# A change to a kernel

A Trainium2 kernel in Tile. Each change is traced through the code before it is run; then its result is given, and at the end why.

## The inputs

From the reference program:

~~~python
kernel_name = 'mk_gps_d2_gnn_r16_37ac4c'
~~~

The reference program's inputs, by name, type and shape:

~~~text
x: float32 [3125, 256]
src: int32 [103125]
dst: int32 [103125]
edge_type_8: int32 [103125]
L0_gnn_theta_w: float32 [256, 256]
L0_gnn_theta_b: float32 [256]
L0_gnn_phi_w: float32 [256, 256]
L0_gnn_phi_b: float32 [256]
L0_mix_W_qkv: float32 [256, 768]
L0_mix_b_qkv: float32 [768]
L0_mix_W_out: float32 [256, 256]
L0_mix_b_out: float32 [256]
L0_ffn_Wr: float32 [256, 8]
L0_ffn_br: float32 [8]
L0_ffn_W1: float32 [8, 256, 512]
L0_ffn_b1: float32 [8, 512]
L0_ffn_W2: float32 [8, 512, 256]
L0_ffn_b2: float32 [8, 256]
L0_ffn_gamma: float32 [256]
L0_ffn_beta: float32 [256]
L1_gnn_basis: float32 [4, 256, 256]
L1_gnn_comp: float32 [8, 4]
L1_gnn_loop_w: float32 [256, 256]
L1_gnn_h_bias: float32 [256]
L1_gnn_ln_gamma: float32 [256]
L1_gnn_ln_beta: float32 [256]
L1_mix_W_qkv: float32 [256, 384]
L1_mix_W_out: float32 [128, 256]
L1_mix_b_out: float32 [256]
L1_ffn_gamma: float32 [256]
L1_ffn_beta: float32 [256]
L1_ffn_Wr: float32 [256, 8]
L1_ffn_br: float32 [8]
L1_ffn_W1: float32 [8, 256, 512]
L1_ffn_b1: float32 [8, 512]
L1_ffn_W2: float32 [8, 512, 256]
L1_ffn_b2: float32 [8, 256]
~~~

## The kernel

This version passes the check below. Parts that the changes do not touch are left out, as marked.

~~~python
import math
from collections import deque
from contextlib import ExitStack
import concourse.bass as bass
import concourse.tile as tile
from concourse import mybir
from concourse.bass import ds
from concourse.masks import make_identity
from concourse._compat import with_exitstack
F32 = mybir.dt.float32
BF16 = mybir.dt.bfloat16
I32 = mybir.dt.int32
# ... lines 13 to 15 left out
PSUM = bass.MemoryType.PSUM
DRAM = bass.MemoryType.DRAM
P = 128
D = 256
# ... lines 20 to 50 left out
GROUPS1 = tuple(range(b, a) for a, b in zip(CUTS1, CUTS1[1:]))
GROUPS1 = GROUPS1[2:4] + GROUPS1[:2] + GROUPS1[4:]
# ... lines 53 to 58 left out
    n = STEPS[t]
    for made in range(1, NT):
        p = made / NT
        if P * sum(math.comb(n, i) * p**i * (1 - p) ** (n - i) for i in range(k + 1)) <= RARE:
            return made
    return NT
NEEDS = {t: [tables_needed(t, k) for k in range(STEPS[t])] for t in EARLY}
SOON = {t: sum(k < NT for k in NEEDS[t]) for t in EARLY}
SOONEST = max(SOON.values())
def rows(t):
    return LAST if t == NT - 1 else P
def chunks(n, most):
# ... lines 71 to 76 stand in the diff
    V, S, G, PE = nc.vector, nc.scalar, nc.gpsimd, nc.tensor
    dram = ctx.enter_context(tc.tile_pool(name="dram", bufs=1, space=DRAM))
# ... lines 79 to 87 stand in the diff
    ntab = dram.tile([NPAD, D + W + 1], F32, name="ntab")
    x = keep.tile([P, NT, D], F32, name="x")
    xT = keep.tile([P, 2, NPAD], F32, name="xT")
    ident = keep.tile([P, P], F32, name="ident")
    make_identity(nc, ident)
    ones = keep.tile([P, P], F32, name="ones")
    V.memset(ones, 1.0)
    ones_row = ones[0:1, :]
    upto = keep.tile([P, P], F32, name="upto")
    G.affine_select(out=upto, in_=ones, compare_op=ALU.is_ge, fill=0.0, base=0, pattern=[[1, P]], channel_multiplier=-1)
    io128 = keep.tile([P, P], BF16, name="io128")
    G.iota(io128, pattern=[[1, P]], base=0, channel_multiplier=0, allow_small_or_imprecise_dtypes=True)
# ... lines 100 to 105 left out
    before = keep.tile([P, NX, NX], F32, name="before")
    G.iota(before, pattern=[[1, NX], [-1, NX]], base=0, channel_multiplier=0, allow_small_or_imprecise_dtypes=True)
    V.tensor_scalar(before, before, 0.0, None, op0=ALU.is_gt)
    def row_load(name, ap, n, pool):
        t = pool.tile([1, n], F32, name=name)
        S.dma_start(t, ap.rearrange("(o n) -> o n", o=1))
        return t
# ... lines 113 to 116 left out
    def mat_load(name, ap, pool, n, eng=None):
        k = ap.shape[0] // P
# ... lines 119 to 123 left out
        V.bn_stats(out=st, in_=src)
        V.bn_aggr(out=mv, in_=st)
# ... lines 126 to 136 left out
    def to_xT(t, src):
        pt = ps_tr.tile([P, 2, P], F32, name="pt")
# ... lines 139 to 147 left out
    def gather(dst, table, idx):
        G.indirect_dma_start(
            out=dst, out_offset=None, in_=table, in_offset=bass.IndirectOffsetOnAxis(ap=idx, axis=0)
        )
    def top2(lg, nt, pool):
        gt = pool.tile([P, nt, NX, NX], F32, name="t2_gt")
# ... lines 154 to 157 left out
        V.tensor_tensor(gt, other, mine, op=ALU.is_gt)
        V.tensor_tensor(eq, other, mine, op=ALU.is_equal)
        V.tensor_tensor(eq, eq, before[:, None, :, :].to_broadcast(sh), op=ALU.mult)
        V.tensor_tensor(gt, gt, eq, op=ALU.add)
        rank = pool.tile([P, nt, NX], F32, name="t2_rank")
        V.reduce_sum(rank, gt, axis=AX.X)
        mx = pool.tile([P, nt, 1], F32, name="t2_mx")
        V.reduce_max(mx, lg, axis=AX.X)
        w = pool.tile([P, nt, NX], F32, name="t2_w")
        V.tensor_tensor(w, lg, mx.to_broadcast([P, nt, NX]), op=ALU.subtract)
        S.activation(w, w, AF.Exp)
        sel = pool.tile([P, nt, NX], F32, name="t2_sel")
        V.tensor_scalar(sel, rank, 1.5, None, op0=ALU.is_lt)
        V.tensor_tensor(w, w, sel, op=ALU.mult)
        sm = pool.tile([P, nt, 1], F32, name="t2_sum")
        V.reduce_sum(sm, w, axis=AX.X)
        V.reciprocal(sm, sm)
        V.tensor_tensor(w, w, sm.to_broadcast([P, nt, NX]), op=ALU.mult)
# ... lines 176 to 178 left out
        V.reduce_max(mx, src, axis=AX.X)
        V.tensor_scalar(dst, src, mx, None, op0=ALU.subtract)
# ... lines 181 to 183 left out
        V.tensor_scalar(dst, dst, sm, None, op0=ALU.mult)
    def gather_at(dst, table, idx):
        G.indirect_dma_start(
            out=dst, out_offset=None, in_=table, in_offset=bass.IndirectOffsetOnAxis(ap=idx, axis=1)
        )
    def scatter(table, idx, src):
        G.indirect_dma_start(
            out=table, out_offset=bass.IndirectOffsetOnAxis(ap=idx, axis=0), in_=src, in_offset=None
        )
    def general():
        gctx = ExitStack()
        gk = gctx.enter_context(tc.tile_pool(name="gk", bufs=1))
# ... lines 196 to 230 left out
        def starts_of(dst_tile, ep, evp):
# ... lines 232 to 239 left out
            ph = ps_acc.tile([P, NT], F32, name="ph", tag="acc1")
# ... lines 241 to 266 left out
            pc = ps_mm.tile([P, 512], F32, name="mm")
            PE.matmul(pc[:, :NT], upto, cnt, start=True, stop=True)
            ptot = ps_mm.tile([P, 512], F32, name="mm")
# ... lines 270 to 272 left out
            run = evp.tile([P, NT], F32, name="run")
            V.tensor_tensor_scan(run, ones[:, :NT], tot, 0.0, ALU.mult, ALU.add)
            st = evp.tile([P, NT], F32, name="st")
            V.tensor_tensor(st, run, tot, op=ALU.subtract)
# ... lines 277 to 279 left out
        def sort_edges(dst_i):
# ... lines 281 to 284 left out
            with tc.tile_pool(name="srt", bufs=1) as sp:
                with tc.tile_pool(name="srt_h", bufs=1) as ep:
# ... lines 287 to 292 left out
                with tc.For_i(0, EPAD, P) as e0:
# ... lines 294 to 299 left out
                    pr = ps_tr.tile([P, 2, P], F32, name="pt")
                    PE.transpose(pr[:, 0, :], df.to_broadcast([P, P]), ident)
                    same = sp.tile([P, P], F32, name="same")
# ... lines 303 to 330 left out
        def edge_pass(gp, table, idx, scal, op0, op1, fill):
            hv = hist.rearrange("(p t) d -> p t d", t=TE)
            prev = None
            for g in range(NG):
                gt = gp.tile([P, GK, D], F32, name="gt")
                for k in range(GK):
                    gather(gt[:, k, :], table, idx[:, g * GK + k : g * GK + k + 1])
                for k in range(GK):
                    s = g * GK + k
                    if s:
                        V.scalar_tensor_tensor(gt[:, k, :], prev, scal[:, s : s + 1], gt[:, k, :], op0=op0, op1=op1)
                    prev = gt[:, k, :]
                nc.sync.dma_start(hv[:, g * GK : (g + 1) * GK, :], gt)
                for f in fill.get(g, ()):
                    f()
            return prev
        def carry_over(last, ctl, op0, op1, neut):
            pt = ps_tr.tile([P, 2, P], F32, name="pt")
# ... lines 349 to 353 left out
            pb = ps_tr.tile([P, 2, P], F32, name="pt")
# ... lines 355 to 360 left out
        with ExitStack() as l0x:
            l0w = l0x.enter_context(tc.tile_pool(name="l0w", bufs=1))
            th_T = mat_load("th_T", a["th_T"], l0w, D)
            b_gnn = row_load("b_gnn", a["th_b"], D, l0w)
            b_phi = row_load("b_phi", a["ph_b"], D, l0w)
            V.tensor_tensor(b_gnn, b_gnn, b_phi, op=ALU.add)
            w_qkv = mat_load("w_qkv", a["m0_qkv"], l0w, 3 * D)
            b_qkv = row_load("b_qkv", a["m0_bqkv"], 3 * D, l0w)
            w_vT = mat_load("w_vT", a["m0_vT"], l0w, D)
            w_o = mat_load("w_o", a["m0_out"], l0w, D)
            b_mix = row_load("b_mix", a["m0_bout"], D, l0w)
            b_v = l0w.tile([P, 2], F32, name="b_v")
            S.dma_start(b_v, a["m0_bqkv"][2 * D :].rearrange("(c p) -> p c", p=P))
            with tc.tile_pool(name="e0", bufs=1) as e0p:
# ... lines 375 to 385 left out
                pl_ = ps_tr.tile([P, 2, P], F32, name="pt")
# ... lines 387 to 392 left out
                def node_index():
                    with tc.tile_pool(name="nix", bufs=1) as ep:
# ... lines 395 to 404 left out
                        for name, v in (("c_last", le), ("c_first", st)):
# ... lines 406 to 410 left out
                            chunk_of.append(r)
# ... lines 412 to 416 left out
                pkv = ps_acc.tile([P, 2, D], F32, name="pkv", tag="acc2")
                pnk = [None]
                def mix_tile(t):
                    if t == 0:
                        pnk[0] = ps_acc.tile([P, D], F32, name="pnk", tag="acc1")
                    r = rows(t)
                    pq = ps_mm.tile([P, 512], F32, name="mm")
                    tok_mm(pq, w_qkv[:, :, :512], t, stop=False)
                    PE.matmul(pq, ones_row, b_qkv[:, :512], start=False, stop=True)
                    pvv = ps_mm.tile([P, 512], F32, name="mm")
# ... lines 427 to 448 left out
                    pt = ps_tr.tile([P, 2, P], F32, name="pt")
# ... lines 450 to 461 left out
                u_mix = l0w.tile([P, 2, D], F32, name="u_mix")
                w_vo = l0w.tile([P, 2, D], F32, name="w_vo")
                def mix_weights():
                    for m in range(2):
                        pw = ps_mm.tile([P, 512], F32, name="mm")
# ... lines 467 to 471 left out
                    pr = ps_mm.tile([P, 512], F32, name="mm")
# ... lines 473 to 486 left out
                        pu = ps_mm.tile([P, 512], F32, name="mm")
# ... lines 488 to 493 left out
                for t in range(NT):
                    fill.setdefault(1 + t, []).append(lambda t=t: mix_tile(t))
                fill.setdefault(30, []).append(node_index)
                with tc.tile_pool(name="m0", bufs=2) as m0, tc.tile_pool(name="gp0", bufs=2) as gp:
                    last = edge_pass(gp, bg_rows[:], src_i, pen, ALU.min, ALU.max, fill)
                    carry_over(last, c_pen, ALU.min, ALU.max, 0)
            fin = l0x.enter_context(tc.tile_pool(name="fin0", bufs=3))
            pmean = ps_acc.tile([P, D], F32, name="pmean", tag="acc1")
            mv1 = gk.tile([P, NT, 2], F32, name="mv")
            rs1 = gk.tile([P, NT], F32, name="rs")
            for g in range(5):
                tiles = range(5 * g, 5 * g + 5)
                for t in tiles:
# ... lines 507 to 510 left out
                    pa = ps_mm.tile([P, 512], F32, name="mm")
                    tok_mm(pa[:, :D], th_T, t, stop=False)
                    PE.matmul(pa[:, :D], ones_row, b_gnn, start=False, stop=True)
                    pm = ps_mm.tile([P, 512], F32, name="mm")
# ... lines 515 to 525 left out
                for t in tiles:
# ... lines 527 to 529 left out
                    PE.matmul(pmean, ones[:r, :], xt_tok[:r, t, :], start=(t == 0), stop=(t == NT - 1))
        with ExitStack() as f0x:
            f0 = f0x.enter_context(tc.tile_pool(name="f0", bufs=1))
# ... lines 533 to 536 left out
            f0p = f0px.enter_context(tc.tile_pool(name="f0p", bufs=1))
# ... lines 538 to 543 left out
            S.activation(mean, pmean, AF.Copy, scale=1.0 / NN)
# ... lines 545 to 611 left out
            f0m = f0x.enter_context(tc.tile_pool(name="f0m", bufs=2))
# ... lines 613 to 620 left out
                        ph = ps_mm.tile([P, 512], F32, name="mm")
# ... lines 622 to 631 left out
                    py = ps_mm.tile([P, 512], F32, name="mm")
# ... lines 633 to 656 left out
                        ph = ps_mm.tile([P, 512], F32, name="mm")
# ... lines 658 to 660 left out
        with ExitStack() as l1x:
            l1w = l1x.enter_context(tc.tile_pool(name="l1w", bufs=1))
            w_loop = mat_load("w_loop", a["loop_w"], l1w, D)
            b_h = row_load("b_h", a["h_bias"], D, l1w)
# ... lines 665 to 669 left out
            b1o = row_load("b1o", a["m1_bout"], D, l1w)
# ... lines 671 to 673 left out
            br1 = row_load("br1", a["f1_br"], NX, l1w)
# ... lines 675 to 684 left out
            pctx = ps_acc.tile([P, P], F32, name="pctx", tag="acc2")
# ... lines 686 to 688 left out
                    pq = ps_mm.tile([P, 512], F32, name="mm")
# ... lines 690 to 701 left out
            def att_ctx(t):
                r = rows(t)
                pvv = ps_mm.tile([P, 512], F32, name="mm")
# ... lines 705 to 707 left out
                pt = ps_tr.tile([P, 2, P], F32, name="pt")
# ... lines 709 to 715 left out
                pm = ps_mm.tile([P, 512], F32, name="mm")
# ... lines 717 to 719 left out
            for g in range(7):
                fill.setdefault(1 + g, []).append(lambda g=g: att_qk(g))
            fill.setdefault(8, []).append(att_softmax)
            for t in range(NT):
                fill.setdefault(9 + t, []).append(lambda t=t: att_ctx(t))
            fill.setdefault(9 + NT, []).append(att_end)
            with tc.tile_pool(name="gp1", bufs=2) as gp:
                last = edge_pass(
                    gp, htab.rearrange("n (r d) -> (n r) d", r=NX), idx2, cont, ALU.mult, ALU.add, fill
                )
                carry_over(last, c_mul, ALU.mult, ALU.add, 1)
            fin = l1x.enter_context(tc.tile_pool(name="fin1", bufs=3))
# ... lines 732 to 743 left out
                    pa = ps_mm.tile([P, 512], F32, name="mm")
# ... lines 745 to 756 left out
                    pm = ps_mm.tile([P, 512], F32, name="mm")
# ... lines 758 to 777 left out
                    pl = ps_mm.tile([P, 512], F32, name="mm")
# ... lines 779 to 781 left out
            with tc.tile_pool(name="t2", bufs=1) as t2p:
                w_full, _ = top2(lg1, NT, t2p)
                V.tensor_copy(wf, w_full)
        with tc.tile_pool(name="f1", bufs=2) as f1:
            b2a = f1.tile([NX, D], F32, name="b2a", bufs=1)
            nc.sync.dma_start(b2a, a["f1_b2"])
            for e in range(NX):
# ... lines 789 to 792 left out
                for g in range(7):
                    tiles = range(4 * g, min(4 * g + 4, NT))
                    n = len(tiles) * P
                    if e == 0:
                        for t in tiles:
                            pt = ps_tr.tile([P, 2, P], F32, name="pt")
# ... lines 799 to 801 left out
                            pb = ps_mm.tile([P, 512], F32, name="mm")
                            PE.matmul(pb[:, :D], wT, b2a, start=True, stop=True)
                            V.tensor_tensor(x[:, t, :], x[:, t, :], pb[:, :D], op=ALU.add)
                    hT = f1.tile([P, FC, 512], F32, name="hT1")
                    for f in range(FC):
                        ph = ps_mm.tile([P, 512], F32, name="mm")
# ... lines 808 to 814 left out
                        py = ps_mm.tile([P, 512], F32, name="mm")
# ... lines 816 to 838 left out
    with ExitStack() as prx:
        prx.enter_context(
# ... lines 841 to 844 left out
        pre = prx.enter_context(tc.tile_pool(name="pre", bufs=1))
        bsp = prx.enter_context(tc.tile_pool(name="bsp", bufs=5))
# ... lines 847 to 880 left out
        for at, t in enumerate(EARLY):
# ... lines 882 to 904 left out
                pb = ps_mm.tile([P, 512], F32, name="mm")
# ... lines 906 to 935 left out
        V.tensor_scalar(half, dval, 0.5, None, op0=ALU.add)
# ... lines 937 to 986 left out
        V.tensor_scalar(real, dval, float(NN), None, op0=ALU.is_lt)
# ... lines 988 to 1015 left out
        for j in range(LT // BLOCK):
            pt = ps_tr.tile([P, 2, P], F32, name="pt")
# ... lines 1018 to 1025 left out
        V.scalar_tensor_tensor(idx2, src_i, float(NX), typ_i, op0=ALU.mult, op1=ALU.add)
# ... lines 1027 to 1032 left out
        V.tensor_tensor(w_b, w_b, th0, op=ALU.subtract)
# ... lines 1034 to 1040 left out
        pe_ = ps_mm.tile([P, 512], F32, name="mm")
# ... lines 1042 to 1048 left out
        V.tensor_tensor(dg, dg, real, op=ALU.mult)
# ... lines 1050 to 1052 left out
        V.tensor_tensor(key, key, real, op=ALU.mult)
# ... lines 1054 to 1065 left out
                pc = ps_mm.tile([P, 512], F32, name="mm")
# ... lines 1067 to 1081 left out
        V.tensor_tensor(big, dst_i, nxt_i, op=ALU.is_gt)
        V.reduce_sum(bad[:LP, 1:2], big, axis=AX.X)
        V.tensor_scalar(bad[:LP, 1:2], bad[:LP, 1:2], float(1 << 17), None, op0=ALU.mult)
        V.tensor_tensor(own_e, src_i, dst_i, op=ALU.is_equal)
        V.tensor_tensor(big, nxt_i, dst_i, op=ALU.is_gt)
# ... lines 1087 to 1094 left out
        V.tensor_tensor(cum, cum, own, op=ALU.add)
        node_table(fives[3])
        edges_leave((4,))
        V.tensor_tensor(cum, cum, hot_1, op=ALU.mult)
# ... lines 1099 to 1107 left out
        V.tensor_scalar(r_hi, r_i, 7, None, op0=ALU.logical_shift_right)
# ... lines 1109 to 1114 left out
        slot = pre.tile([P, NT], F32, name="slot")
        V.tensor_scalar(slot, rank, -1.0, float((NT - 1) * P), op0=ALU.mult, op1=ALU.add)
        V.scalar_tensor_tensor(slot, lo_f, 2.0, slot, op0=ALU.mult, op1=ALU.add)
        slots = pre.tile([P, NT, NX], F32, name="slots")
# ... lines 1119 to 1133 left out
        V.reduce_sum(steps, fits, axis=AX.X)
        more = pre.tile([P, NT], F32, name="more")
        V.tensor_scalar(more, rank, P / 2 - 0.5, float(SPILL), op0=ALU.is_lt, op1=ALU.mult)
        V.tensor_tensor(steps, steps, more, op=ALU.add)
        V.tensor_tensor(steps, dg, steps, op=ALU.is_gt)
        V.reduce_sum(bad[:, 0:1], steps, axis=AX.X)
        pc = ps_mm.tile([P, 512], F32, name="mm")
# ... lines 1141 to 1144 left out
        pi = ps_mm.tile([P, 512], F32, name="mm")
# ... lines 1146 to 1159 left out
    def fast():
        fx = ExitStack()
        ek = fx.enter_context(tc.tile_pool(name="ek", bufs=1))
        htab = dram.tile([NPAD, NX * D], F32, name="htab_f")
        otab = dram.tile([NPAD, D], F32, name="otab")
        h_rows = htab.rearrange("n (r d) -> (n r) d", r=NX)
        idx2 = ek.tile([P, NT, U], I32, name="idx2g")
        accp = fx.enter_context(tc.tile_pool(name="accp", bufs=5))
        own_i = ek.tile([P, NT], I32, name="own_i")
        soon = ek.tile([P, len(EARLY), SOONEST], I32, name="soon")
        sure = ek.tile([P, len(EARLY), SOONEST], F32, name="sure")
        V.memset(sure, 1.0)
# ... lines 1172 to 1178 stand in the diff
                accs = []
                left = sum(STEPS[t] for t in tiles)
# ... lines 1181 to 1187 stand in the diff
                    for i, (k0, k1) in enumerate(zip(cuts_, cuts_[1:])):
                        gw = gp.tile([P, 4, wide], F32, name="gt")
                        def rows_of(a, b):
                            return gw[:, k1 - b : k1 - a, :D]
                        for k in range(k0, k1):
                            dst = begun[:, 1, :] if own and k == 0 else gw[:, k1 - 1 - k, :]
                            gather(dst, table, ids[:, U - 2 - k : U - 1 - k])
                            if i and (k - k0) % 2:
                                V.tensor_tensor(ends if k == n - 1 else run, run, rows_of(k - 1, k + 1), op=op)
                        if i == 0:
                            if odd:
                                one = begun if own else rows_of(0, 2)
                                V.tensor_tensor(run[:, 0, :], one[:, 0, :], one[:, 1, :], op=op)
                                V.tensor_copy(run[:, 1, :], rows_of(k1 - 1, k1)[:, 0, :])
                            else:
                                V.tensor_tensor(run, begun if own else rows_of(0, 2), rows_of(k1 - 2, k1), op=op)
                        if seen is not None:
                            seen(t, i, k0, k1, gw)
                        if t == 0 and i == 3:
                            d = run[: P // 2, 0, :]
                            V.tensor_tensor(d, d, spill, op=op)
                        rate = min(max(sum(c for c, _ in bg) / left, pace[0]), pace[1])
                        left -= k1 - k0
                        credit = min(credit, 0.0) + rate * (k1 - k0) if bg else 0.0
                        aside()
# ... lines 1213 to 1216 left out
                    acc = accp.tile([P, D], F32, name="acc")
                    V.tensor_tensor(acc, ends[:, 0, :], ends[:, 1, :], op=op)
                    if t == NT - 1:
                        pj = ps_mm.tile([P, 512], F32, name="mm")
                        PE.matmul(pj[: P // 2, :D], ident[:, P // 2 :], acc, start=True, stop=True)
                        spill = ek.tile([P // 2, D], F32, name="spill")
                        S.copy(spill, pj[: P // 2, :D])
                    accs.append(acc)
                after(g, tiles, accs)
        xx = ExitStack()
        xtp = xx.enter_context(tc.tile_pool(name="xtp", bufs=1, side="right"))
# ... lines 1228 to 1235 left out
        pmean = [None]
        def begin():
            nonlocal f0k, f0h, f0b, w1, w2, b1, b2, w_rel, basis, gam, bet, w_first, missed, guessed, part, inside
            f0k = f0x.enter_context(tc.tile_pool(name="f0k", bufs=1, side="right"))
            f0h = f0x.enter_context(tc.tile_pool(name="f0h", bufs=2, side="right"))
            f0b = f0bx.enter_context(tc.tile_pool(name="f0b", bufs=1, side="right"))
# ... lines 1242 to 1258 left out
            pl = ps_mm.tile([P, 512], F32, name="mm")
# ... lines 1260 to 1298 left out
        def guess():
            S.copy(part, pmean[0])
            mean = f0k.tile([P, 2], F32, name="mean_a")
            S.activation(mean, pmean[0], AF.Copy, scale=1.0 / (SEEN * P))
# ... lines 1303 to 1306 left out
        def settle():
            mean = f0k.tile([P, 2], F32, name="mean_b")
            V.tensor_tensor(mean, part, pmean[0], op=ALU.add)
# ... lines 1310 to 1328 left out
                    ph = ps_mm.tile([P, 512], F32, name="mm")
# ... lines 1330 to 1337 left out
            ph = ps_mm.tile([P, 512], F32, name="mm") if ph is None else ph
# ... lines 1339 to 1351 left out
                py = pys[t] = ps_mm.tile([P, 512], F32, name="mm")
# ... lines 1353 to 1380 left out
        with ExitStack() as l0x:
            l0w = l0x.enter_context(tc.tile_pool(name="l0w", bufs=1))
# ... lines 1383 to 1385 left out
            in_last = l0w.tile([P, 1], I32, name="in_last")
            nc.sync.dma_start(in_last[P // 2 :, :], in_i[: P // 2, 0:1])
            V.tensor_copy(in_last[: P // 2, :], in_i[: P // 2, NT - 1 :])
            def ask(upto):
                for t in ORDER[asked[0] : upto]:
                    row = nrows[t] = l0w.tile([P, D + W + 1], F32, name="nrow", bufs=6)
                    gather(row, ntab[:], in_i[:, t : t + 1] if t < NT - 1 else in_last)
                asked[0] = max(asked[0], upto)
            def fetch(upto):
                ask(upto)
                for t in ORDER[fetched[0] : upto]:
                    row = nrows.pop(t)
                    has = l0w.tile([P, W], F32, name="has")
# ... lines 1399 to 1404 left out
                        V.memset(idx2[h:, t, :], PAD)
                        V.tensor_scalar(
                            idx2[h:, t, U - 1 - SPILL : U - 1], edges[h:, :SPILL], float(PAD), None, op0=ALU.add
                        )
                    S.copy(x[:, t, :], row[:, :D])
                fetched[0] = max(fetched[0], upto)
            order0 = [t for tiles in GROUPS for t in tiles]
            def rows_asked(t):
                if t not in idx1:
                    idx1[t] = l0w.tile([P, U], I32, name="idx1", bufs=3)
                    V.tensor_scalar(idx1[t], idx2[:, t, :], 3, None, op0=ALU.logical_shift_right)
# ... lines 1416 to 1421 stand in the diff
                if k0 == 0:
                    slots_of[t] = l0w.tile([P, U], F32, name="slots", bufs=2)
                V.tensor_copy(slots_of[t][:, U - 1 - k1 : U - 1 - k0], gw[:, : k1 - k0, D])
                n = order0.index(t) + 1
                if i == 2 and n < NT:
                    rows_asked(order0[n])
                if k1 == STEPS[t]:
                    idx1.pop(t)
                    e = slice(U - 1 - STEPS[t], U - 1)
                    kind = l0w.tile([P, U], I32, name="kind")
                    V.tensor_scalar(kind[:, e], idx2[:, t, e], NX - 1, None, op0=ALU.bitwise_and)
# ... lines 1433 to 1439 left out
            def all_sure():
                n = l0w.tile([P, 1], F32, name="n_sure")
                V.reduce_sum(n, sure.rearrange("p t k -> p (t k)"), axis=AX.X)
                pn = ps_mm.tile([P, 512], F32, name="mm")
# ... lines 1444 to 1448 left out
            def sorted_edges(t):
                n, m, at = STEPS[t], SOON[t], EARLY.index(t)
                full = -(-n // 8) * 8
                keys = l0w.tile([P, 32], F32, name="keys")
                best = l0w.tile([P, 32], F32, name="best")
                nums = l0w.tile([P, 32], I32, name="nums")
# ... lines 1455 to 1474 left out
            fetch(1)
            w_rt = a["f0_WrT"].rearrange("(e c p) -> p c e", c=2, p=P)
            with nc.allow_non_contiguous_dma(reason="a small matrix, turned round"):
                for c in range(2):
                    nc.sync.dma_start(wr0[:, c, :], w_rt[:, c, :])
            w_tm = l0w.tile([P, 2, 2 * D], F32, name="w_tm")
            nc.sync.dma_start(w_tm[:, :, :D], a["th_T"].rearrange("(c p) n -> p c n", p=P))
            th_T = w_tm[:, :, :D]
            w_own = mat_load("w_own", a["ph_T"], l0w, D)
            V.tensor_tensor(w_own, w_own, th_T, op=ALU.subtract)
            b_tm = l0w.tile([1, 2 * D], F32, name="b_tm")
# ... lines 1486 to 1497 stand in the diff
            S.dma_start(b_qkv[:, : 3 * D], a["m0_bqkv"].rearrange("(o n) -> o n", o=1))
            for m in range(2):
                at = slice(3 * D + m, 3 * D + m + 1)
                V.reduce_sum(w_qkv[:, :, at], w_qkv[:, :, m * D : (m + 1) * D], axis=AX.X)
                V.tensor_scalar(w_qkv[:, :, at], w_qkv[:, :, at], -1.0 / D, None, op0=ALU.mult)
                V.reduce_sum(b_qkv[:, at], b_qkv[:, m * D : (m + 1) * D], axis=AX.X)
                V.tensor_scalar(b_qkv[:, at], b_qkv[:, at], -1.0 / D, None, op0=ALU.mult)
            w_vT = mat_load("w_vT", a["m0_vT"], m0w, D)
            w_o = mat_load("w_o", a["m0_out"], m0w, D)
            b_v = m0w.tile([P, 2], F32, name="b_v")
            S.dma_start(b_v, a["m0_bqkv"][2 * D :].rearrange("(c p) -> p c", p=P))
# ... lines 1509 to 1526 left out
            pkv = ps_acc.tile([P, 2, D], F32, name="pkv", tag="acc2")
            pnk = [None]
            def mix_tile(t):
                if t == 0:
                    pnk[0] = ps_acc.tile([P, D], F32, name="pnk", tag="acc1")
                r = rows(t)
                pq = ps_mm.tile([P, 512], F32, name="mm")
                tok_mm(pq, w_qkv[:, :, :512], t, stop=False)
                PE.matmul(pq, ones_row, b_qkv[:, :512], start=False, stop=True)
                pvv = ps_mm.tile([P, 512], F32, name="mm")
# ... lines 1537 to 1566 left out
                pt = ps_tr.tile([P, 2, P], F32, name="pt")
# ... lines 1568 to 1570 left out
            u_mix = l0w.tile([P, 2, D], F32, name="u_mix")
            w_vo = w_tm[:, :, D:]
            def mix_weights():
                pw = ps_mm.tile([P, 512], F32, name="mm")
# ... lines 1575 to 1580 left out
                pr = ps_mm.tile([P, 512], F32, name="mm")
# ... lines 1582 to 1586 left out
            def mix_end():
# ... lines 1588 to 1592 left out
                kvT = m0.tile([P, 2, D], F32, name="kvT", bufs=1)
                for c in range(2):
                    V.scalar_tensor_tensor(
                        kvT[:, c, :], pkv[:, c, :], float(NN) ** -0.5, rn, op0=ALU.mult, op1=ALU.mult
                    )
                pu = ps_mm.tile([P, 512], F32, name="mm")
                for m in range(2):
                    for c in range(2):
                        PE.matmul(
                            pu[:, m * D : (m + 1) * D], kvT[:, c, m * P : (m + 1) * P], w_o[:, c, :],
                            start=(c == 0), stop=(c == 1),
                        )
# ... lines 1605 to 1610 stand in the diff
                    self.tiles, self.accs, self.k = tiles, accs, len(tiles)
                    self.mv = small.tile([P, 4, 2], F32, name="mv1")
                    self.rs = small.tile([P, 4], F32, name="rs1")
                    self.pa, self.po = {}, {}
                def products(self, j):
                    t = self.tiles[j]
                    po = self.po[j] = ps_tr.tile([P, D], F32, name="pt")
                    tok_mm(po, w_own, t)
                    pa = self.pa[j] = ps_mm.tile([P, 512], F32, name="mm")
                    tok_mm(pa, w_tm, t, stop=False)
                    for c in range(2):
                        PE.matmul(
                            pa[:, D:], xt_q[:, t, c, :], u_mix[:, c, :], start=False, stop=False, skip_group_check=True
                        )
                    PE.matmul(pa, ones_row, b_tm, start=False, stop=True)
                def sums(self, j):
                    t, mg, pa = self.tiles[j], self.accs[j], self.pa.pop(j)
                    V.tensor_tensor(mg, mg, self.po.pop(j), op=ALU.max)
                    V.tensor_tensor(mg, mg, pa[:, :D], op=ALU.add)
                    V.scalar_tensor_tensor(x[:, t, :], mg, 0.0, x[:, t, :], op0=ALU.max, op1=ALU.add)
                    V.tensor_tensor(x[:, t, :], x[:, t, :], pa[:, D:], op=ALU.add)
                    stats(x[:, t, :], self.mv[:, j, :])
                    if j == self.k - 1:
                        V.tensor_scalar(self.rs[:, : self.k], self.mv[:, : self.k, 1], EPS, None, op0=ALU.add)
                        S.activation(self.rs[:, : self.k], self.rs[:, : self.k], AF.Sqrt)
                def norms(self):
# ... lines 1637 to 1643 stand in the diff
                        for c in range(2):
                            PE.matmul(
                                pmean[0][:, c : c + 1], xt_tok[:r, t, c * P : (c + 1) * P], ones[:r, 0:1],
                                start=(t in (1, SEEN + 1) and c == 0), stop=(t in (SEEN, 0)),
                                skip_group_check=True,
                            )
                        to_xT(t, xt_tok[:, t, :])
                def jobs(self):
                    def step(i):
                        if i < self.k:
                            self.products(i)
                        if i > 0:
# ... lines 1656 to 1668 left out
            for i in range(NT + 4):
                bg.append((7.0 if i < NT else 3.0, lambda i=i: mix_step(i)))
# ... lines 1671 to 1674 left out
            def after0(g, tiles, accs):
# ... lines 1676 to 1684 left out
                for ts in GROUPS[: g + 1] if g == SURE else [tiles] if g > SURE else []:
                    bg.append((5.0 * len(ts), lambda ts=ts: hidden(ts)))
                    if waiting:
                        bg.append(waiting.pop())
                    bg.append((4.0 * len(ts), lambda ts=ts: (outputs_a(ts), outputs_out(ts))))
                    waiting.append((1.0 * len(ts), lambda ts=ts: outputs_b(ts)))
                if g == len(GROUPS) - 2:
                    bg.append((4.0, lambda: None))
                    bg.append(waiting.pop())
                if g == len(GROUPS) - 2:
                    fin.append(Fin0(GROUPS[-1], None))
                    bg.append((2.5, lambda: fin[0].products(0)))
            fin, waiting = [], []
            pieces = [0]
            def ahead():
                pieces[0] += 1
                fetch(2 + (pieces[0] + 3) // 5)
                ask(2 + (pieces[0] + 4) // 5)
# ... lines 1703 to 1709 stand in the diff
                f0bx.close()
            ET = mybir.EngineType
            with tc.manual_schedule(engines={ET.DVE, ET.Pool, ET.PE, ET.Activation}):
                fin[0].sums(0)
                fin[0].norms()
                routing = settle()
                next(routing)
                ts = GROUPS[-1]
                phs = [hidden_products(ts, i) for i in range(2)]
                for _ in routing:
                    pass
# ... lines 1721 to 1752 left out
        gp = fx.enter_context(tc.tile_pool(name="gp1", bufs=5))
        sump = fx.enter_context(tc.tile_pool(name="sump", bufs=1))
        sums = sump.tile([P, len(EARLY), D], F32, name="sums")
        with ExitStack() as tx:
            tx.enter_context(tc.manual_schedule(engines={mybir.EngineType.DVE, mybir.EngineType.Pool}))
            tp = tx.enter_context(tc.tile_pool(name="tp", bufs=2, side="right"))
            ready = []
            class Four:
                def __init__(self, tiles):
                    self.tiles, self.k = tiles[::-1], len(tiles)
                    self.s = slice(tiles[0], tiles[-1] + 1)
                def mixed(self, j):
# ... lines 1765 to 1797 left out
                def steps(self):
                    at = range(self.k)
                    return [
                        [lambda j=j: self.mixed(j) for j in at], [lambda j=j: self.added(j) for j in at],
                        [lambda j=j: self.summed(j) for j in at], [lambda j=j: self.normed(j) for j in at],
                    ]
                def table(self, j, between):
# ... lines 1805 to 1808 left out
                        ph = ps_mm.tile([P, 512], F32, name="mm")
# ... lines 1810 to 1829 left out
            def early(done):
                jobs = []
                until = TABLE * (len(ready) + 1.6)
                while max(clock[0], TABLE * len(ready)) < until:
# ... lines 1834 to 1839 left out
                    if ks and not any(t in EARLY for t in owns):
                        k = min(todo[t] for t in ks)
                        ks = [t for t in ks if todo[t] == k]
                        gt = gp.tile([P, 4, D], F32, name="gt")
# ... lines 1844 to 1848 left out
                        adds.append((clock[0], gt, [EARLY.index(t) for t in ks]))
# ... lines 1850 to 1877 left out
            for four, after in zip(fours, fours[1:] + [None]):
                steps = after.steps() if after is not None else []
# ... lines 1880 to 1884 left out
                for j in range(four.k):
                    mine = [job for part_ in steps[each * j : each * (j + 1)] for job in part_]
                    while adds and adds[0][0] + 4.0 < TABLE * len(ready):
                        mine.append(lambda a=adds.popleft(): add_up(*a[1:]))
                    per = -(-len(mine) // 4)
                    four.table(j, [mine[per * b : per * (b + 1)] for b in range(4)])
                    ready.append(four.tiles[j])
# ... lines 1892 to 1896 left out
        with ExitStack() as l1x:
            l1w = l1x.enter_context(tc.tile_pool(name="l1w", bufs=1))
# ... lines 1899 to 1903 left out
            b_h = row_load("b_h", a["h_bias"], D, l1w)
# ... lines 1905 to 1908 left out
            S.dma_start(betf, a["f1_beta"].rearrange("(c p) -> p c", p=P))
            wr1 = mat_load("wr1", a["f1_Wr"], l1w, NX)
            br1 = bcast_load("br1", a["f1_br"], NX, l1w)
            b2a = l1w.tile([NX, D], F32, name="b2a")
            S.dma_start(b2a, a["f1_b2"])
            b1 = l1w.tile([P, NX, FC], F32, name="b1")
            S.dma_start(b1, a["f1_b1"].rearrange("(e p) f -> p e f", p=P))
            wf = l1w.tile([P, NT, NX], F32, name="wf")
            fin = l1x.enter_context(tc.tile_pool(name="fin1", bufs=1))
            f1 = l1x.enter_context(tc.tile_pool(name="f1", bufs=3))
            wp = l1x.enter_context(tc.tile_pool(name="wp", bufs=1))
            w1s, w2s = [None] * NX, [None] * NX
            def load_expert(e, pool):
                w1s[e] = mat_load(f"w1_{e}", a["f1_W1"][e], pool, F, nc.sync)
                w2s[e] = mat_load(f"w2_{e}", a["f1_W2"][e], pool, D, nc.sync)
            kx = ExitStack()
            kp = kx.enter_context(tc.tile_pool(name="kp", bufs=1))
            w1qkv = mat_load("w1qkv", a["m1_qkv"], kp, 3 * P, nc.sync)
            w1o = kp.tile([P, D], F32, name="w1o")
            nc.sync.dma_start(w1o, a["m1_out"])
            bet1 = bcast_load("bet1", a["g1_beta"], D, l1w)
            bout1 = bcast_load("bout1", a["m1_bout"], D, kp)
            V.tensor_tensor(bet1, bet1, bout1, op=ALU.add)
            kT = kp.tile([P, NPAD], F32, name="kT")
            kmax = kp.tile([P, 1], F32, name="kmax")
            ksum = kp.tile([P, 1], F32, name="ksum")
            blocks = kp.tile([P, P], F32, name="blocks")
            V.memset(blocks, 0.0)
            for h in range(4):
                V.memset(blocks[32 * h : 32 * h + 32, 32 * h : 32 * h + 32], 1.0)
            pctx = ps_acc.tile([P, D], F32, name="pctx", tag="acc2")
            def att_k(g):
                n = min(512, NPAD - 512 * g)
                pq = ps_mm.tile([P, 512], F32, name="mm")
# ... lines 1943 to 1952 left out
            def centered():
                w_v = w1qkv[:, :, 2 * P :]
                pv[0] = ps_acc.tile([P, D], F32, name="pv", tag="acc1")
# ... lines 1956 to 1967 left out
            def att_ctx(t):
                r = rows(t)
                pt = ps_tr.tile([P, 2, P], F32, name="pt")
# ... lines 1971 to 1974 left out
            def att_sum():
                S.copy(g_t, pctx)
                pt = ps_tr.tile([P, 2, P], F32, name="pt")
# ... lines 1978 to 1985 left out
            def shifted(q):
                d = x[:, QUADS[q], :]
                V.tensor_tensor(d, d, bet1[:, None, :].to_broadcast(list(d.shape)), op=ALU.add)
            def att_end():
                cx = kp.tile([P, P], F32, name="cx")
                V.tensor_tensor(cx, pv[0][:, P : 2 * P], blocks, op=ALU.mult)
                pm = ps_mm.tile([P, 512], F32, name="mm")
# ... lines 1993 to 1995 left out
                pt = ps_tr.tile([P, 2, P], F32, name="pt")
# ... lines 1997 to 2001 left out
                    pu = ps_mm.tile([P, 512], F32, name="mm")
# ... lines 2003 to 2005 left out
                wl = l1x.enter_context(tc.tile_pool(name="wl", bufs=1))
                for e in range(5, NX):
                    load_expert(e, wl)
            class Group:
                def __init__(self, tiles, accs):
                    self.tiles, self.accs = tiles, accs
                    self.k, self.s = len(tiles), slice(tiles[0], tiles[-1] + 1)
                    self.at0, self.n = tiles[0] * P, sum(rows(t) for t in tiles)
                    self.hT, self.ys = {}, []
                def loops(self, a, b):
                    for j in range(a, min(b, self.k)):
                        pa = self.pa[j] = ps_mm.tile([P, 512], F32, name="mm")
# ... lines 2018 to 2072 left out
                def routes_a(self):
                    k, n = self.k, self.k * P
                    for c in range(2):
                        pt = ps_tr.tile([P, 512], F32, name="pt")
# ... lines 2077 to 2082 left out
                    self.pl = ps_tr.tile([P, 512], F32, name="pt")
# ... lines 2084 to 2098 left out
                def shares(self):
                    pt = ps_tr.tile([P, 512], F32, name="pt")
# ... lines 2101 to 2107 left out
                    hT = self.hT[e] = f1.tile([P, FC, 4 * P], F32, name="hT1")
                    for f in range(FC):
                        ph = ps_mm.tile([P, 512], F32, name="mm")
# ... lines 2111 to 2116 left out
                def bank(self):
                    turn[0] += 1
                    return ps_acc.tile([P, 512], F32, name="py", tag=f"acc{1 + turn[0] % 2}")
                def constants(self):
                    for j0 in range(0, self.k, 2):
# ... lines 2122 to 2128 left out
                        self.ys.append((None, two, pb))
                def outputs(self, e):
                    hT = self.hT.pop(e)
                    for j0 in range(0, self.k, 2):
# ... lines 2133 to 2141 left out
                        self.ys.append((e, two, py))
# ... lines 2143 to 2183 left out
            def aside():
# ... lines 2185 to 2188 left out
            for g in range(7):
                bg.append((1.6, lambda g=g: att_k(g)))
            bg.append((6.0, att_softmax))
            for t in range(NT):
                bg.append((1.2, lambda t=t: att_ctx(t)))
                if t % 5 == 0:
                    bg.append((0.0, lambda e=t // 5: load_expert(e, wp)))
            bg.append((3.0, centered))
            bg.append((3.0, att_sum))
            bg.append((6.0, att_end))
            for q in (4, 3, 5, 6, 2, 1, 0):
                bg.append((2.0, lambda q=q: shifted(q)))
            late = []
            def after1(g, tiles, accs):
                first, rest = Group(tiles, accs).jobs()
                for i, job in enumerate(first):
                    if late and i in (0, 3, 5, 7):
                        bg.append(late.pop(0))
                    bg.append(job)
                bg.extend(rest[:-4])
                late[:] = rest[-4:]
                if g == len(GROUPS1) - 1:
                    bg.extend(late)
            inits, order1 = {}, [t for tiles in GROUPS1[2:] for t in tiles]
            def load_init(t):
                inits[t] = fin.tile([P, 2, D], F32, name="begun", bufs=2)
                if t in owns:
                    gather(inits[t][:, 0, :], h_rows, own_i[:, t : t + 1])
                else:
                    nc.sync.dma_start(inits[t][:, 0, :], otab[t * P : (t + 1) * P, :])
            def begin1(t):
                i = order1.index(t) + 1
# ... lines 2221 to 2226 stand in the diff
                for g, pair in enumerate(PAIRS):
                    left = sum(STEPS[t] - todo[t] for t in EARLY)
                    while any(todo[t] < STEPS[t] for t in pair):
                        gt = gp.tile([P, 4, D], F32, name="gt")
                        n = 0
                        for h in range(2):
                            ts = [t for t in pair if todo[t] < STEPS[t]]
                            for i, t in enumerate(ts):
                                at = U - 1 - STEPS[t] + todo[t]
                                gather(gt[:, 2 * h + i, :], h_rows, idx2[:, t, at : at + 1])
                                todo[t] += 1
                            if ts:
                                e = EARLY.index(ts[0])
                                d = sums[:, e : e + len(ts), :]
                                V.tensor_tensor(d, d, gt[:, 2 * h : 2 * h + len(ts), :], op=ALU.add)
                            n += len(ts)
                        rate = min(max(sum(c for c, _ in bg) / left, 0.9), 2.0)
                        left -= n
                        credit = min(credit, 0.0) + rate * n if bg else 0.0
                        aside()
                        while bg and credit > 0.0:
                            cost, job = bg.popleft()
                            job()
                            credit -= cost
# ... lines 2251 to 2263 stand in the diff
        fast()
    undone = nc.values_load(redo[0:1, 0:1])
    with tc.If(undone > 0):
        general()
def _layouts(i):
    import numpy as np
    def padded(v, n, fill):
        w = np.full((n, 1), fill, v.dtype)
        w[: len(v), 0] = v
        return w
    def cols(b):
        e = b.shape[0]
        return b.reshape(e, FC, P).transpose(0, 2, 1).reshape(e * P, FC)
    return {
# ... lines 2278 to 2284 left out
        "ph_b": i["L0_gnn_phi_b"],
# ... lines 2286 to 2316 left out
def kernel(**inputs):
# ... lines 2318 to 2322 left out
    for name, v in _layouts({k: np.asarray(v) for k, v in inputs.items()}).items():
        v = np.ascontiguousarray(v)
        arrays[f"in_{name}_dram"] = v
        args[name] = nc.dram_tensor(
            f"in_{name}_dram", v.shape, mybir.dt.from_np(v.dtype), kind="ExternalInput"
# ... lines 2328 to 2333 left out
~~~

## The check

Each version is built for the chip and then run in the instruction-level simulator with its race detector on. The run must end, and the outputs must be finite and agree with the reference within bounds. A version can fail by a data race, a semaphore race, a deadlock, NaN or inf, wrong values, a read of memory that it has not written, or a refusal by the build. The simulator fills memory that was never written with NaN and refuses most reads of bytes that still belong to an earlier tile. Tile gives a tile its slot at its first write; tiles of one tag take their slots in the order in which the code first writes them, while other ready work may be reordered; a deadlock over slots is found when the kernel is built.

## Change 1, to the kernel above

~~~diff
--- before.py
+++ after.py
@@ -71,6 +71,12 @@
     k = -(-n // most)
     at = [n * i // k for i in range(k + 1)]
     return list(zip(at, at[1:]))
+class Turns:
+    def __init__(self, pool):
+        self.pool, self.k, self.n = pool, 2, 0
+    def tile(self, shape, dtype, name):
+        self.n += 1
+        return self.pool.tile(shape, dtype, name=name, tag=f"tr{self.n % self.k}")
 @with_exitstack
 def gps_kernel(ctx: ExitStack, tc: tile.TileContext, a, out):
     nc = tc.nc
@@ -79,9 +85,8 @@
     keep = ctx.enter_context(tc.tile_pool(name="keep", bufs=1))
     small = ctx.enter_context(tc.tile_pool(name="small", bufs=6))
     work = ctx.enter_context(tc.tile_pool(name="work", bufs=2))
-    ps_mm = ctx.enter_context(tc.tile_pool(name="ps_mm", bufs=3, space=PSUM))
-    ps_run = ctx.enter_context(tc.tile_pool(name="ps_run", bufs=1, space=PSUM))
-    ps_tr = ctx.enter_context(tc.tile_pool(name="ps_tr", bufs=2, space=PSUM))
+    ps_mm = ctx.enter_context(tc.tile_pool(name="ps_mm", bufs=4, space=PSUM))
+    ps_tr = Turns(ctx.enter_context(tc.tile_pool(name="ps_tr", bufs=1, space=PSUM)))
     ps_acc = ctx.enter_context(tc.tile_pool(name="ps_acc", bufs=1, space=PSUM))
     btab = dram.tile([NPAD, ROW], F32, name="btab")
     e_idx = dram.tile([EPAD // W + 2, W], F32, name="e_idx")
@@ -1172,7 +1177,7 @@
         wr0 = ek.tile([P, 2, NX], F32, name="wr0")
         comp = bcast_load("comp", a["comp"], 4 * NX, ek)
         br = bcast_load("br0", a["f0_br"], NX, ek)
-        def edge_pass(gp, table, wide, idx, op, bg, after, groups, pace, acc_of, aside, seen=None):
+        def edge_pass(gp, table, wide, idx, op, bg, after, groups, pace, acc_of, run_of, aside, seen=None):
             credit = 0.0
             spill = None
             for g, tiles in enumerate(groups):
@@ -1181,7 +1186,7 @@
                 for t in tiles:
                     begun, ends = acc_of(t)
                     ids = idx(t)
-                    run = ps_run.tile([P, 2, D], F32, name="run")
+                    run = run_of()
                     n, own = STEPS[t], begun is not None
                     odd = (n + own) % 2
                     cuts_ = [0] + list(range(4 - odd - own, n, 4)) + [n]
@@ -1416,6 +1421,11 @@
             def begin0(t):
                 rows_asked(t)
                 return None, l0w.tile([P, 2, D], F32, name="ends")
+            mixed = []
+            def run0():
+                if mixed:
+                    return ps_acc.tile([P, 2, D], F32, name="run", tag="acc2")
+                return l0w.tile([P, 2, D], F32, name="run")
             places = l0w.tile([P, U], F32, name="places")
             G.iota(places, pattern=[[-1, U]], base=0, channel_multiplier=0, allow_small_or_imprecise_dtypes=True)
             def seen0(t, i, k0, k1, gw):
@@ -1486,12 +1496,12 @@
             b_gnn, b_mix = b_tm[:, :D], b_tm[:, D:]
             S.dma_start(b_gnn, a["th_b"].rearrange("(o n) -> o n", o=1))
             S.dma_start(b_mix, a["m0_bout"].rearrange("(o n) -> o n", o=1))
-            b_phi = row_load("b_phi", a["ph_b"], D, l0w)
-            V.tensor_tensor(b_gnn, b_gnn, b_phi, op=ALU.add)
             gp = l0x.enter_context(tc.tile_pool(name="gp0", bufs=6))
             m0x = ExitStack()
             m0w = m0x.enter_context(tc.tile_pool(name="m0w", bufs=1))
             m0 = m0x.enter_context(tc.tile_pool(name="m0", bufs=2))
+            b_phi = row_load("b_phi", a["ph_b"], D, m0w)
+            V.tensor_tensor(b_gnn, b_gnn, b_phi, op=ALU.add)
             w_qkv = m0w.tile([P, 2, 3 * D + 2], F32, name="w_qkv")
             S.dma_start(w_qkv[:, :, : 3 * D], a["m0_qkv"].rearrange("(c p) n -> p c n", p=P))
             b_qkv = m0w.tile([1, 3 * D + 2], F32, name="b_qkv")
@@ -1605,6 +1615,7 @@
                 yield
                 V.tensor_copy(u_mix, pu.rearrange("p (m d) -> p m d", m=2))
                 m0x.close()
+                mixed.append(True)
                 begin()
             class Fin0:
                 def __init__(self, tiles, accs):
@@ -1637,7 +1648,7 @@
                     V.reciprocal(self.rs[:, : self.k], self.rs[:, : self.k])
                     for j, t in enumerate(self.tiles):
                         if t in (1, SEEN + 1):
-                            pmean[0] = ps_acc.tile([P, 2], F32, name="pmean", tag=f"acc{1 + (t > 1)}")
+                            pmean[0] = ps_acc.tile([P, 2], F32, name="pmean", tag="acc1")
                         normalize(xt_tok[:, t, :], x[:, t, :], self.mv[:, j, :], self.rs[:, j : j + 1])
                         V.tensor_tensor(x[:, t, :], x[:, t, :], bet, op=ALU.add)
                         r = rows(t)
@@ -1703,7 +1714,7 @@
             with tc.manual_schedule(engines={mybir.EngineType.DVE, mybir.EngineType.Pool}):
                 edge_pass(
                     gp, btab[:], ROW, idx1.get, ALU.max, bg, after0, GROUPS, (0.9, 1.3),
-                    begin0, ahead, seen0,
+                    begin0, run0, ahead, seen0,
                 )
                 while bg:
                     bg.popleft()[1]()
@@ -2221,6 +2232,8 @@
                 if i < len(order1):
                     load_init(order1[i])
                 return inits[t], fin.tile([P, 2, D], F32, name="ends")
+            def run1():
+                return ps_tr.pool.tile([P, 2, D], F32, name="run", tag="tr1")
             def first_groups():
                 credit = 0.0
                 load_init(order1[0])
@@ -2251,13 +2264,15 @@
                     after1(g, pair, [sums[:, EARLY.index(t), :] for t in pair])
             with tc.manual_schedule(engines={mybir.EngineType.DVE, mybir.EngineType.Pool}):
                 first_groups()
+                ps_tr.k = 1
                 edge_pass(
                     gp, h_rows, D, lambda t: idx2[:, t, :], ALU.add, bg, lambda g, *a: after1(g + 2, *a),
-                    GROUPS1[2:], (0.9, 1.3), begin1, aside,
+                    GROUPS1[2:], (0.9, 1.3), begin1, run1, aside,
                 )
                 while bg:
                     bg.popleft()[1]()
                     flush()
+        ps_tr.k = 2
         fx.close()
     unfit = nc.values_load(flag[0:1, 0:1])
     with tc.If(unfit < 1):
~~~

### Trace

1. Hunks in diff order.
 - A new `Turns` class hands out tags `tr{n % k}`, k starting at 2.
 - PSUM pools: `ps_mm` goes 3 → 4, `ps_run` is removed, and `ps_tr` becomes bufs=1 with tags tr0/tr1.
 - `edge_pass` gains `run_of`, and `run` comes from `run_of()`.
 - Layer 0 gets `mixed` and `run0`: SBUF `l0w`, then PSUM acc2.
 - `b_phi` moves from `l0w` to `m0w`.
 - `mixed.append(True)` follows `m0x.close()`.
 - Both `pmean` tiles take acc1.
 - `run0` is passed to the first call.
 - Layer 1 gets `run1` on tag tr1, `ps_tr.k = 1` before its pass and `= 2` after.

2. PSUM banks. Before: 3 + 1 + 2 + acc1 + acc2 = 8. After: 4 + (tr0, tr1) = 6, plus acc1, acc2 = 8. The run tile is 2 x 256 x 4 = 2048 B, exactly one 2 KiB bank, and `pt` at [P, 512] is also 2048 B. The total fits in the 8 banks per partition that the Trainium skill's PSUM page gives.

3. Is each `ps_tr` call legal for `Turns.tile(shape, dtype, name)`? Printed calls pass a shape, `F32` and `name="pt"`, with no tag or bufs. `run1` needs an explicit tag and goes through `ps_tr.pool`, which is the real pool. All match.

4. Alternation against two free slots. Formerly one long-held `pt` left the other slot to cycle. Now the second tile after a held one lands on its tag. With n = 1, 2, 3 the tags are tr1, tr0, tr1. The long-held tile in layer 0 is `self.po[j]`, written in `products(j)` and last read in `sums(j)`. The printed step does `products(i)` and then, for i > 0, what should be `sums(i-1)`. First trips: po0 tr0, po1 tr1, sums(0) frees tr0, po2 tr0, sums(1) frees tr1. Each new tile waits only for a sum that stands earlier in DVE order. `norms` follows the last sum, so its `to_xT` tiles find both tags free or soon free.

5. The early `fin[0].products(0)` for `GROUPS[-1]` is held until `fin[0].sums(0)` after the pass. Does any `pt` come between? It is queued behind the jobs of the group before, including `waiting.pop()`. The printed allocations of `hidden` and `outputs` are `ps_mm` only. `sums(0)` precedes `norms()`, where the next `pt` appears. A tile between them is not visible; parts of `after0` are left out.

6. `run0`. While `mixed` is empty the run is `l0w` SBUF with one slot, as `ps_run` had one. All its writers and readers are DVE instructions in written order. The operation `V.tensor_tensor(run, run, rows_of(...))` then has SBUF inputs starting at partition 0, so no quadrants differ. The spill trip uses `run[: P // 2]` with `spill`, both starting at 0. Legal.

7. The switch to acc2. `pkv` holds acc2 for the whole mixing accumulation. Its final printed reader is the `kvT` DVE operation in `mix_end`, which precedes the `yield`, the `u_mix` copy and `mixed.append(True)`. A tile already under way keeps its SBUF run, and the next `run_of()` takes acc2. Its first write comes after the `kvT` reads in DVE order, so it cannot wait on something behind itself. The run has one PSUM input per instruction (`rows_of` is SBUF). The Trainium skill's PSUM page permits at most one, and 4-byte writes are fine.

8. `pmean` on acc1. `pnk` held acc1 during mixing, and the first `pmean` already used acc1 in the passing version. The second is allocated at t == SEEN+1. `guess` reads `pmean[0]` by name, so it must be called before the rebinding; its two ScalarE reads then precede the second tile's PE write. `part` carries the old sums in SBUF. The new first matmul has `start=True` at c == 0, which clears the bank's bits; column 1 then finds its bit clear and overwrites. `settle` reads the second tile, and no other acc1 user is printed before it. This also keeps acc2 free for runs, with no clash between `pmean` and `run`.

9. `b_phi` in `m0w`. The pool is now opened before `row_load`; the load writes it and the add into `b_gnn` reads it once. `b_gnn` lives in `b_tm` of `l0w`, which survives `m0x.close()`. Pool sizes: `l0w` gains 2048 - 1024 = 1024 B and `m0w` gains 1024 B, so the peak is 2048 B higher before the close and 1024 B after. The total cannot be formed from the printed lines; the room left is unknown.

10. Layer 1, `k = 1`. From here n % 1 = 0, so every `pt` is on tr0 and runs are on tr1, with no mixing. Does one slot suffice? In `routes_a` the two `pt` tiles are made in turn, then `self.pl`; `shares` transposes values derived from `pl`, so `pl` should have been read first. The evacuating lines are left out. `late` delays only the last four jobs of a group, and the printed `outputs` allocate from `bank()`, acc tags. `att_ctx` and `att_sum` use one `pt` each.

11. The changeover. Could a tr1 tile from `first_groups` still be unread when the first run is written on DVE? If `self.pl` sat on tr1 with its DVE reader still queued in `bg`, the run's write would wait on a later DVE instruction. For the second pair, `left` counts only that pair's steps, and the rate aims to empty `bg`, capped at 2.0. An uncapped drain reaches the tail of the group jobs, past routing. Whether the cap binds depends on the unseen STEPS and `todo`. This stays an open risk, not a finding.

12. Runs in layer 1. `run1` is first written by DVE at i == 0 and last read by DVE before the next tile's first write, one slot as before. `ps_tr.k = 2` is restored before `general`, where tr0/tr1 alternate again with short-lived tiles (`pt` then `pb`, `pr`).

13. Weighing. No certain fault appears. The riskiest new access is the acc2 run after `pkv`, closed by `mixed.append(True)` behind the `kvT` and `u_mix` operations. The remainder is a slot deadlock at the `k = 1` changeover or inside the single-slot routing, then SBUF space for 2 KiB more. The forecast is a pass.

Verdict before the run: it passes the check (chance of passing: 73 in 100).

### Result

The version deadlocked.

~~~text
DeadlockException: Deadlock detected!
Tile begun_10754 (needed by I-10755, InstDMACopy from kernel.py::2229) is waiting for a slot of tag 'begun' (without tag= or offset=, a tile's tag is its name) of pool 'fin1' (bufs=2); all of that tag's slots are held by begun_10027, begun_10497.
Tile gt_10701 (needed by I-10704, InstDMACopy from kernel.py::154) is waiting for a slot of tag 'gt' (without tag= or offset=, a tile's tag is its name) of pool 'gp1' (bufs=5); all of that tag's slots are held by gt_10501, gt_10541, gt_10600, gt_10615, gt_10658.
Tile run_10500 (needed by I-10508, InstTensorTensor from kernel.py::1205) is waiting for a slot of tag 'tr1' of pool 'ps_tr' (bufs=1); all of that tag's slots are held by pt_10492.
Tile py_10692 (needed by I-10693, InstMatmult from kernel.py::2149) is waiting for a slot of tag 'acc1' of pool 'ps_acc' (bufs=1); all of that tag's slots are held by py_10591.
Tile hT1_10718 (needed by I-10722, InstActivation from kernel.py::2127) is waiting for a slot of tag 'hT1' (without tag= or offset=, a tile's tag is its name) of pool 'f1' (bufs=3); all of that tag's slots are held by hT1_10574, hT1_10632, hT1_10675.
Tile mm_10770 (needed by I-10771, InstMatmult from kernel.py::2123) is waiting for a slot of tag 'mm' (without tag= or offset=, a tile's tag is its name) of pool 'ps_mm' (bufs=4); all of that tag's slots are held by mm_10719, mm_10723, mm_10727, mm_10731.
If the tiles on a line above must be live at the same time, raise bufs= for their tag or give some of them another tag.
  line 2345, in kernel: with tile.TileContext(nc) as tc:
~~~

## Trying a fix

Step 11 found this fault: `run_10500` needs `tr1`, which `pt_10492`, likely `self.pl`, holds. `ps_tr.k = 1` comes too late, after `first_groups()` has handed out that `pt`. The repair must keep `tr1` free throughout the jobs that can outlive `first_groups()`.

~~~diff
--- before.py
+++ after.py
@@ -2264,6 +2264,6 @@
                     after1(g, pair, [sums[:, EARLY.index(t), :] for t in pair])
             with tc.manual_schedule(engines={mybir.EngineType.DVE, mybir.EngineType.Pool}):
+                ps_tr.k = 1
                 first_groups()
-                ps_tr.k = 1
                 edge_pass(
                     gp, h_rows, D, lambda t: idx2[:, t, :], ALU.add, bg, lambda g, *a: after1(g + 2, *a),
~~~

Every `pt` queued by layer 1's jobs now goes to `tr0`, so the first run's write on `tr1` waits for no later DVE job. PSUM stays at 8 banks. The new risk is one slot for `att_ctx`, `att_sum`, `att_end` and the first pair's routing; the pass already asked that of later groups. Left-out evacuations could still hide a second hold, and the numerical check has yet to run. Chance of passing: 83 in 100.

The patched version passed the check.

The pass confirms that keeping `tr1` from the `pt` tiles of `first_groups()` clears the deadlock. It does not confirm `self.pl`, which was inferred through left-out lines, and the patched version was not run on a chip. The patch cures the fault for the check and keeps the change; it gives up the alternation of `pt` over two slots in those jobs. Emptying `bg` before `ps_tr.k = 1` is another place to try; it was not run.

## Why change 1 failed

A slot is freed only after its tile's last access, and `manual_schedule` keeps DVE in written order, so a DVE write must not need a slot whose tile has a last access that stands behind that write in DVE order, or that waits on something that does. The check's note on slots gives the first write as the moment a slot is needed, and the ordered stream gives the DVE order; the note does not say when a slot is freed. Before the change the runs had a pool of their own, `ps_run`, so no queued `pt` could stand in their way.

On a chip. The build stops while the instructions are being ordered, so no program exists and nothing reaches a chip.

The trace in hindsight. Step 11 put the right question and then left it as "an open risk, not a finding". The result answers it: `pt_10492` is on `tr1`, so it was made before the switch, and its slot was not yet free when the run was to be first written. The patch places its making inside `first_groups()`. The second pair's jobs are not the holders: `after1(g, pair, ...)` appends them after the while loop, so they run after `ps_tr.k = 1` and any `pt` they make goes to `tr0`. Which earlier job made `pt_10492`, and whether the cap on `rate` left its reader queued, cannot be read from the printed lines.

Step 13 did name the changeover deadlock, but called the acc2 run the riskiest access and forecast a pass. Step 7 asked of acc2 in layer 0 who still held the slot, and found the closing read written first; the same question for `tr1` had no such line.

To carry over. When a tag is reserved for a new use partway through a manually ordered stream, find the last tile given that tag before the switch and check that its last access neither stands behind the first write of the new tile in that stream nor waits on something that does, counting jobs still queued.
